# A change to a kernel

A Trainium2 kernel in Tile. Each change is traced through the code before it is run; then its result is given, and at the end why.

## The inputs

From the reference program:

~~~python
kernel_name = 'mk_conv_attn_hybrid_d4_conv_nchw128_9806b4'
~~~

The reference program's inputs, by name, type and shape:

~~~text
x: float32 [4, 128, 64, 64]
L0_conv_w_value: float32 [128, 128]
L0_conv_b_value: float32 [128]
L0_conv_w_off: float32 [128, 256]
L0_conv_b_off: float32 [256]
L0_conv_w_out: float32 [128, 128]
L0_conv_b_out: float32 [128]
L0_conv_bn_gamma: float32 [128]
L0_conv_bn_beta: float32 [128]
L0_conv_bn_mean: float32 [128]
L0_conv_bn_var: float32 [128]
L1_conv_lin1_w: float32 [128, 128]
L1_conv_lin1_b: float32 [128]
L1_conv_dw_w: float32 [128, 1, 3, 3]
L1_conv_dw_b: float32 [128]
L1_conv_fc_in_w: float32 [128, 32]
L1_conv_mam_in_w: float32 [2, 32, 257]
L1_conv_mam_conv_w: float32 [2, 192, 4]
L1_conv_mam_conv_b: float32 [2, 192]
L1_conv_mam_dt_bias: float32 [2, 1]
L1_conv_mam_A_log: float32 [2, 1]
L1_conv_mam_D: float32 [2, 1]
L1_conv_mam_norm_w: float32 [2, 64]
L1_conv_mam_out_w: float32 [2, 64, 32]
L1_conv_fc_out_w: float32 [32, 128]
L1_conv_bn_g: float32 [128]
L1_conv_bn_b: float32 [128]
L1_conv_conv4_w: float32 [128, 128]
L1_conv_conv4_b: float32 [128]
L2_attn_theta_attn: float32 [8]
L2_attn_phi_ffn: float32 [8]
L2_attn_w1: float32 [2048, 8]
L2_attn_b1: float32 [2048]
L2_attn_w2: float32 [128, 2048]
L2_attn_b2: float32 [128]
L2_attn_gamma1: float32 [128]
L2_attn_beta1: float32 [128]
L2_attn_gamma2: float32 [128]
L2_attn_beta2: float32 [128]
L2_ffn_router_w: float32 [128, 8]
L2_ffn_router_b: float32 [8]
L2_ffn_expert_w: float32 [8, 128, 128]
L2_ffn_expert_b: float32 [8, 128]
L3_attn_W1: float32 [256, 16]
L3_attn_b1: float32 [16]
L3_attn_w2: float32 [16, 1]
L3_attn_b2: float32 [1]
L3_ffn_router_w: float32 [128, 8]
L3_ffn_router_b: float32 [8]
L3_ffn_expert_w: float32 [8, 128, 128]
L3_ffn_expert_b: float32 [8, 128]
~~~

## The kernel

This version passes the check below. Parts that the changes do not touch are left out, as marked.

~~~python
from contextlib import ExitStack
import concourse.bass as bass
import concourse.tile as tile
from concourse import mybir
from concourse.masks import make_identity
from concourse._compat import with_exitstack
F32 = mybir.dt.float32
I32 = mybir.dt.int32
AF = mybir.ActivationFunctionType
ALU = mybir.AluOpType
AX = mybir.AxisListType
PSUM = bass.MemoryType.PSUM
DRAM = bass.MemoryType.DRAM
P = 128
NB = 4
HW = 64
L = HW * HW
NT = L // P
WP = HW + 2
NQ = 4352
PADC = WP * (WP + 1)
G, KP, CG = 8, 9, 16
GK = G * KP
NE = 8
FF = 2048
NFC = FF // P
DI = 64
MAGIC = 12582912.0
TWO_PI_HI = 6.28125
TWO_PI_LO = 0.0019353071795864769
INV_TWO_PI = 0.15915494309189535
HALF_PI = 1.5707963267948966
COLS = [
    ("bn0_g", 1), ("bn0_b", 1), ("bn0_m", 1), ("bn0_v", 1), ("b_out", 1),
    ("lin1_b", 1), ("dw_w", 9), ("dw_b", 1), ("bn_g", 1), ("bn_b", 1),
    ("conv4_b", 1), ("norm_w", 1), ("cb_B", 1), ("cb_C", 1),
    ("ffn_b1", NFC), ("ffn_b2", 1), ("att_b1", 1),
]
ROWS = [
    ("b_value", P), ("b_off", G * 27), ("tm_bias", 2 * 192), ("dt_bias", 2),
    ("A_log", 2), ("D", 2), ("theta", 8), ("phi", 8), ("gamma1", P),
    ("beta1", P), ("gamma2", P), ("beta2", P), ("router_b2", NE),
    ("router_b3", NE), ("att_b2", 1),
]
def _places(fields):
    at, out = 0, {}
    for name, n in fields:
        out[name] = slice(at, at + n)
        at += n
    return out, at
COL, NCOLS = _places(COLS)
ROW, NROWS = _places(ROWS)
class InOrder:
    class Engine:
        def __init__(self, tc, engine):
            self.tc, self.engine = tc, engine
        def __getattr__(self, name):
            op = getattr(self.engine, name)
            return lambda *args, **kwargs: self.tc.keep_in_program_order(op(*args, **kwargs))
    def __init__(self, tc):
        for name in ("tensor", "vector", "scalar", "gpsimd"):
            setattr(self, name, self.Engine(tc, getattr(tc.nc, name)))
class Kernel:
    def __init__(self, ctx, tc, ins, out):
        self.tc, self.nc, self.ins, self.out = tc, tc.nc, ins, out
        nc = self.nc
        self.const = ctx.enter_context(tc.tile_pool(name="const", bufs=1))
        self.X = self.const.tile([P, NB * L], F32, name="X")
        self.cols = self.const.tile([P, NCOLS], F32, name="cols")
        self.rows = self.const.tile([P, NROWS], F32, name="rows")
        nc.scalar.dma_start(self.cols, ins["cols"])
        nc.scalar.dma_start(self.rows, ins["rows"].partition_broadcast(P))
        self.ident = self.const.tile([P, P], F32, name="ident")
        make_identity(nc, self.ident)
        self.ones = self.const.tile([P, P], F32, name="ones")
        nc.vector.memset(self.ones, 1.0)
        self.eps5 = self.const.tile([P, 1], F32, name="eps5")
        nc.vector.memset(self.eps5, 1e-5)
        self.halfpi = self.const.tile([P, 1], F32, name="halfpi")
        nc.vector.memset(self.halfpi, HALF_PI)
    def col(self, name):
        return self.cols[:, COL[name]]
    def row(self, name):
        return self.rows[:, ROW[name]]
    def load(self, pool, name, shape, view=None, eng=None):
        t = pool.tile(shape, F32, name=f"w_{name}")
        (eng or self.nc.scalar).dma_start(t, self.ins[name] if view is None else view)
        return t
    def layer0(self):
        tc, nc, X = self.tc, self.nc, self.X
        R, R2 = 1, 2
        W, W2 = 2 * R + 3, 2 * R2 + 3
        E = R2 + 1
        NR = HW // 2
        TG = 4
        NQS = NR // TG
        NO = 27
        M = TG * G
        TW = HW + 2 * E
        NWO = P + NO * G
        with ExitStack() as outer:
            fp = outer.enter_context(tc.tile_pool(name="d0x", bufs=1))
            over = fp.tile([1, 1], I32, name="over")
            with ExitStack() as ctx:
                cp = ctx.enter_context(tc.tile_pool(name="d0c", bufs=1))
                sm = ctx.enter_context(tc.tile_pool(name="d0s", bufs=3))
                vp = ctx.enter_context(tc.tile_pool(name="d0v", bufs=1))
                wp = ctx.enter_context(tc.tile_pool(name="d0w", bufs=1))
                qp = ctx.enter_context(tc.tile_pool(name="d0q", bufs=2))
                dram = ctx.enter_context(tc.tile_pool(name="d0d", bufs=1, space=DRAM))
                pa = ctx.enter_context(tc.tile_pool(name="d0pa", bufs=2, space=PSUM))
                pp = ctx.enter_context(tc.tile_pool(name="d0pp", bufs=2, space=PSUM))
                pt = ctx.enter_context(tc.tile_pool(name="d0pt", bufs=2, space=PSUM))
                pc = ctx.enter_context(tc.tile_pool(name="d0pc", bufs=1, space=PSUM))
                pr_ = ctx.enter_context(tc.tile_pool(name="d0pr", bufs=1, space=PSUM))
                for n in range(NB):
                    for h in range(2):
                        s = slice(n * L + h * L // 2, n * L + (h + 1) * L // 2)
                        nc.sync.dma_start(X[:, s], self.ins["x"][n][:, h * L // 2:(h + 1) * L // 2])
# ... lines 120 to 127 left out
                nc.vector.tensor_copy(brow[:, 0:P], self.row("b_value"))
                for dst, src, st in ((w, w_off, 32), (brow, self.row("b_off"), 27)):
                    d5 = dst[:, P:].rearrange("p (a x y g) -> p a x y g", a=3, x=3, y=3)
                    s3 = src.rearrange("p (g j) -> p j g", j=st)
                    for a in range(3):
                        for kx in range(3):
                            j0, step = (2 * kx + a, 6) if a < 2 else (18 + kx, 3)
                            nc.vector.tensor_copy(d5[:, a, kx], s3[:, j0:j0 + 2 * step + 1:step, :])
# ... lines 136 to 191 left out
                def statistics(n, nc):
# ... lines 193 to 199 left out
                    pg = pp.tile([P, 512], F32, name="pg", tag="pp")
# ... lines 201 to 207 left out
                    pg2 = pp.tile([P, 512], F32, name="pg2", tag="pp")
# ... lines 209 to 217 left out
                    pb = pp.tile([P, 512], F32, name="pb", tag="pp")
# ... lines 219 to 224 left out
                for _ in statistics(0, nc):
# ... lines 226 to 232 left out
                def columns(n, q):
                    return slice(n * NR + TG * q, n * NR + TG * (q + 1))
                def tents(om, m, r):
                    D = 2 * r + 1
# ... lines 237 to 239 left out
                    for d in range(-r, r + 1):
                        if abs(d) == r:
                            k = R2 + r - 1
                            nc.scalar.activation(tent[:, d + r, :], o, AF.Relu, bias=shift[:, k:k + 1],
                                                 scale=float(d // r))
                        else:
                            nc.scalar.activation(ab, o, AF.Abs, bias=shift[:, d + R2:d + R2 + 1])
                            nc.scalar.activation(tent[:, d + r, :], ab, AF.Relu, bias=self.ones[:, 0:1],
                                                 scale=-1.0)
                    return tent
                def weights(om, tent, wt, m, r):
                    D = 2 * r + 1
                    N = 2 * r + 3
# ... lines 253 to 256 left out
                    Q = wp.tile([P, D, N, C], F32, name=f"Q{r}", tag="Q")
# ... lines 258 to 265 left out
                    product(Q[:, :, D:N, :], 2, D - 2, D)
# ... lines 267 to 291 left out
                def project(a, k):
# ... lines 293 to 298 left out
                    ps = pp.tile([P, 512], F32, name="psp", tag="pp")
# ... lines 300 to 358 left out
                def exceptions(n):
# ... lines 360 to 377 left out
                    for _ in weights(ocf, tents(ocf, G, R2), wt, G, R2):
# ... lines 379 to 412 left out
                products, wts, read = {}, {}, {}
# ... lines 414 to 417 left out
                def multiply(i, s):
# ... lines 419 to 424 left out
                    products[s] = pr
# ... lines 426 to 428 left out
                def accumulate(i, s):
                    if s == 0:
                        sums[i] = pa.tile([P, TG * P], F32, name="acc")
                    for u in range(W):
                        nc.tensor.matmul(sums[i], self.ident, products[s][:, u, :],
                                         start=(s == 0 and u == 0), stop=(s == W - 1 and u == W - 1))
                def cast(i):
                    at_ = wp.tile([P, TG * P], F32, name="at_")
                    for k in range(TG):
                        ks = slice(k * P, (k + 1) * P)
                        nc.scalar.activation(at_[:, ks], sums[i][:, ks], AF.Copy,
                                             scale=fine[:, i * TG + k:i * TG + k + 1])
# ... lines 441 to 455 left out
                def finish(i, oT):
# ... lines 457 to 460 left out
                    nc.scalar.activation(sl, pO, AF.Silu, bias=bbi, scale=bsc)
                    return sl
                def settle(i, sl):
# ... lines 464 to 472 left out
                before = []
                for r in range(-4, LAST_R + 1):
# ... lines 475 to 499 left out
                    def gathering():
                        for a in before:
                            rank(a)
                        for a in before:
# ... lines 504 to 506 left out
                    for k in range(W):
# ... lines 508 to 522 left out
                        if stat is not None:
                            next(stat, None)
                        if r > 0:
                            if k == 0:
                                for a in before:
# ... lines 528 to 530 left out
                                held = None
                            if k == 2:
                                ohc = [onehot(*which(a), "ohc") for a in before]
                            if k == W - 1:
                                for a, oh in zip(before, ohc):
                                    collect(a, oh)
                        if k == 1:
                            if at_ is not None:
                                turn(r - 1, at_)
                        if r > 0:
                            if held is not None:
                                settle(held[0], finish(*held))
                                held = None
                            if k > 0 and left:
                                i, oh = left.pop(0)
                                held = i, spread(i, oh)
                        if k == TG - 1 and nxt is not None and nxt < NB * NQS:
# ... lines 548 to 555 left out
                        if extra is not None:
                            next(extra, None)
                    before = ahead
# ... lines 559 to 567 left out
                pm = pp.tile([P, 512], F32, name="pm", tag="pp")
# ... lines 569 to 575 left out
    def layer0_gather(self):
        tc, nc, X = self.tc, self.nc, self.X
        for n in range(NB):
            for h in range(2):
                s = slice(n * L + h * L // 2, n * L + (h + 1) * L // 2)
                nc.sync.dma_start(X[:, s], self.ins["x"][n][:, h * L // 2:(h + 1) * L // 2])
        with ExitStack() as ctx:
            cp = ctx.enter_context(tc.tile_pool(name="l0c", bufs=1))
            sm = ctx.enter_context(tc.tile_pool(name="l0s", bufs=2))
# ... lines 585 to 595 left out
            b_off = self.row("b_off")
# ... lines 597 to 622 left out
            for h in range(2):
                hs = slice(64 * h, 64 * h + 64)
                nc.gpsimd.iota(bi[hs].rearrange("p (a b) -> p a b", b=3), pattern=[[0, 3], [1, 3]],
                               base=-1, channel_multiplier=1)
                nc.gpsimd.iota(byi[hs].rearrange("p t (a b) -> p t a b", b=3),
# ... lines 628 to 637 left out
            TQ = 4
            N = TQ * GK
            for n in range(NB):
# ... lines 641 to 668 left out
                for b in range(NQ // P):
                    ps = pt.tile([P, 4, P], F32, name="ps", tag="pt")
                    for k, off in enumerate((0, 1, WP, WP + 1)):
                        s = b * P + off
                        nc.tensor.matmul(ps[:, k, :], XP[:, s:s + P], w_value, start=True, stop=False)
                        nc.tensor.matmul(ps[:, k, :], valid_at(s), self.row("b_value")[0:1, :],
# ... lines 675 to 683 left out
                for q in range(NT // TQ):
# ... lines 685 to 697 left out
                    sxy = ip.tile([P, 2, N], F32, name="sxy")
# ... lines 699 to 706 left out
                    fi = ip.tile([P, 2, N], I32, name="fi")
                    fl = ip.tile([P, 2, N], F32, name="fl")
                    up = ip.tile([P, 2, N], F32, name="up")
# ... lines 710 to 718 left out
                    idx = ip.tile([P, N], I32, name="idx", bufs=2)
# ... lines 720 to 722 left out
                    w4 = ip.tile([P, N, 4], F32, name="w4", bufs=2)
# ... lines 724 to 732 left out
                    for h in range(TQ // 4):
# ... lines 734 to 755 left out
                        nc.scalar.activation(sl, pO, AF.Silu, bias=bbi, scale=bsc)
# ... lines 757 to 759 left out
    def layer1(self):
# ... lines 761 to 763 left out
        NG = 8
        GS = NT // NG
        with ExitStack() as ctx:
# ... lines 767 to 772 left out
            pp = ctx.enter_context(tc.tile_pool(name="l1pp", bufs=1, space=PSUM))
# ... lines 774 to 783 left out
            for t, name in ((taps, "taps4"), (out_wT, "out_wT"), (fc_out, "fc_out")):
                nc.scalar.dma_start(t, self.ins[name])
# ... lines 786 to 799 left out
            nc.scalar.activation(nA, self.row("A_log"), AF.Exp)
# ... lines 801 to 804 left out
            CG = pp.tile([P, 2, 512], F32, name="CG")
            YP = pp.tile([P, 2, 512], F32, name="YP")
# ... lines 807 to 815 left out
            def lines(n, b):
# ... lines 817 to 820 left out
                r0, r1 = 8 * b + 1, min(8 * b + 9, HW)
                if b == 0:
                    nc.gpsimd.memset(lp[:, 0, :], 0.0)
                    r0 = 0
# ... lines 825 to 828 left out
                for r, k in ([(0, 1), (1, 8)] if b == 0 else [(r0, r1 - r0)]):
# ... lines 830 to 836 left out
            def conv(n, b, k):
                lp = lps[n, b]
                if k == 0:
                    co = gp.tile([P, 8, HW], F32, name="co")
                    cos[n, b] = co
                    nc.scalar.activation(co, lp[:, 0:8, 0:HW], AF.Copy, scale=dw[:, 0:1])
# ... lines 843 to 846 left out
            def features(n, b):
# ... lines 848 to 853 left out
                for m in range(4):
                    ms = slice(32 * m, 32 * m + 32)
# ... lines 856 to 875 left out
            def take(g, j):
                q = groups[g]
                psv = q.pt
                nc.vector.tensor_tensor(
                    q.tm[:, j, :].rearrange("p (k d e) -> p d k e", k=3, d=2),
                    psv[:, :, 0:192].rearrange("p d (k e) -> p d k e", k=3),
                    self.row("tm_bias").rearrange("p (d k e) -> p d k e", d=2, k=3), ALU.add)
                nc.vector.tensor_tensor(q.u[:, j, :], psv[:, :, 192], self.row("dt_bias"), ALU.add)
# ... lines 884 to 905 left out
            def lengths(g):
# ... lines 907 to 909 left out
                nc.scalar.activation(e, e, AF.Exp)
                nc.vector.tensor_scalar(w, e, 1.0, None, ALU.add)
                nc.scalar.activation(lg, w, AF.Ln)
# ... lines 913 to 931 left out
            def sums(g):
# ... lines 933 to 939 left out
                q.cs = small("cs")
                q.tot, q.wd = small("tot"), small("wd")
                nc.vector.tensor_copy(q.cs, ps[:, 0:8].rearrange("p (d j) -> p j d", d=2))
                nc.vector.tensor_copy(q.tot, ps[:, 8:16].rearrange("p (j d) -> p j d", d=2))
                nc.vector.tensor_sub(q.wd, q.tot, q.cs)
            def decays(g):
# ... lines 946 to 948 left out
                nc.scalar.activation(q.ecs, q.cs, AF.Exp)
                nc.scalar.activation(q.wd, q.wd, AF.Exp)
                for dr in range(2):
                    hs = slice(64 * dr, 64 * dr + 64)
                    nc.scalar.activation(q.et[hs, :], q.tot[hs, :, dr], AF.Exp)
# ... lines 954 to 962 left out
            def skips(g):
                q = groups[g]
                xv = q.tm[:, :, 0:128].rearrange("p j (d e) -> p j d e", d=2)
                for dr in range(2):
                    nc.scalar.activation(xv[:, :, dr, :], xv[:, :, dr, :], AF.Copy,
                                         scale=self.row("D")[:, dr:dr + 1])
            def masks(g):
                q = groups[g]
                q.lm = gp.tile([P, 2, GS, P], F32, name="lm")
                for dr in range(2):
# ... lines 973 to 975 left out
                    nc.scalar.activation(q.lm[:, dr].rearrange("p j t -> p (j t)"), ps, AF.Exp)
# ... lines 977 to 980 left out
            def block(q, dr, j):
                b = j if dr == 0 else GS - 1 - j
                return q.C[64 * dr:64 * dr + 64, b * P:(b + 1) * P]
            def pairs(g, j):
                q = groups[g]
                for dr in range(2):
                    nc.tensor.matmul(CG[:, dr, j * P:(j + 1) * P], q.B[64 * dr:64 * dr + 64, j * P:(j + 1) * P],
                                     block(q, dr, j), start=True, stop=True)
            state, weighted, outs = {}, {}, {}
            def weigh(g, j):
# ... lines 991 to 996 left out
            def update(g, j):
# ... lines 998 to 1006 left out
                for dr in range(2):
                    nc.tensor.matmul(YP[:, dr, c:c + 64], block(q, dr, j), state[0][64 * dr:64 * dr + 64, :],
# ... lines 1009 to 1032 left out
            def behind(n, p):
# ... lines 1034 to 1045 left out
                nc.scalar.activation(ss, ss, AF.Ln, bias=self.eps5, scale=1.0 / DI)
                nc.scalar.activation(ss, ss, AF.Exp, scale=-0.5)
# ... lines 1048 to 1074 left out
            N = NB * NG
# ... lines 1076 to 1078 left out
            for G in range(-AHEAD, N + 1):
                here = 0 <= G < N
                soon = 0 <= G + 1 < N
                later = 0 <= G + 2 < N
                first = 0 <= G + 3 < N
                now = divmod(G + AHEAD, NG) if G + AHEAD < N else None
                nxt = divmod(G + AHEAD + 1, NG) if G + AHEAD + 1 < N else None
                last = divmod(G + AHEAD - 1, NG) if 0 <= G + AHEAD - 1 < N else None
# ... lines 1087 to 1091 left out
                for j in range(GS):
# ... lines 1093 to 1099 left out
                    if last is not None and j == 0:
                        co = cos[last]
                        nc.scalar.activation(co, co, AF.Silu, bias=self.col("dw_b"))
                    if j == 0 and (later or soon or last is not None):
                        nc.scalar.preload_act_table_set("natural_log_exp_and_others")
                    if now is not None and j == 0:
                        conv(*now, 0)
                    if here:
# ... lines 1108 to 1112 left out
                        elif soon:
                            pairs(G + 1, 0)
                        weigh(G, j)
                    if 0 <= G - 1 < N and j == 0:
# ... lines 1117 to 1119 left out
                    if first:
# ... lines 1121 to 1134 left out
                    if now is not None:
                        for k in ((1, 2), (3, 4), (5, 6), (7, 8))[j]:
                            conv(*now, k)
                    if first:
                        take(G + 3, j)
                    if nxt is not None and j == 1:
                        lines(*nxt)
                    if last is not None and j == 2:
# ... lines 1143 to 1145 left out
                    for b in list(backs):
                        if next(b, b) is b:
                            backs.remove(b)
            for b in backs:
                for _ in b:
# ... lines 1151 to 1166 left out
            def gate(k):
                ks = slice(k * 512, (k + 1) * 512)
# ... lines 1169 to 1190 left out
    def flip(self):
        tc, nc, X = self.tc, self.nc, self.X
        with ExitStack() as ctx:
            sp = ctx.enter_context(tc.tile_pool(name="flip", bufs=3))
            pp = ctx.enter_context(tc.tile_pool(name="flipp", bufs=4, space=PSUM))
            for k in range(NB * 8):
                ps = pp.tile([P, 512], F32, name="psf")
# ... lines 1198 to 1206 left out
    def ln_stats(self, pool, t, g, tag=""):
# ... lines 1208 to 1220 left out
        nc.scalar.activation(rstd, rstd, AF.Sqrt, bias=self.eps5, scale=1.0 / P)
# ... lines 1222 to 1228 left out
    def ln_scalar(self, pool, dst, t, g):
# ... lines 1230 to 1233 left out
        for k in range(g):
            nc.scalar.activation(dst[:, k, :], t[:, k, :], AF.Identity, bias=nmr[:, k:k + 1],
                                 scale=rstd[:, k:k + 1])
    def cos(self, pool, dst, src, shape, name):
# ... lines 1238 to 1244 left out
        nc.scalar.activation(dst, dst, AF.Sin, bias=self.halfpi, scale=-1.0)
    def layer2(self):
# ... lines 1247 to 1249 left out
        with ExitStack() as ctx:
            cp = ctx.enter_context(tc.tile_pool(name="l2c", bufs=1))
            ap = ctx.enter_context(tc.tile_pool(name="l2a", bufs=2))
            sm = ctx.enter_context(tc.tile_pool(name="l2s", bufs=3))
# ... lines 1254 to 1260 left out
            w1v = self.ins["ffn_w1T"].rearrange("q (m k f) -> q m k f", k=NK, f=P)
# ... lines 1262 to 1269 left out
            self.cos(cp, cphi, self.row("phi"), [P, 8], "cphi")
            def bcast(name):
                return self.row(name).unsqueeze(1).to_broadcast([P, GT, P])
            def attend(g):
# ... lines 1274 to 1277 left out
                nc.gpsimd.tensor_tensor(c, u.rearrange("p t (h q) -> p (t h) q", q=8),
                                        self.row("theta").unsqueeze(1).to_broadcast([P, GT * 16, 8]), ALU.add)
# ... lines 1280 to 1296 left out
            def feed(g, x1, q8):
                for h in range(GT // 4):
# ... lines 1299 to 1305 left out
                    def hidden(m):
                        phs = []
                        for k in range(NK):
                            ks = slice(32 * k, 32 * k + 8)
# ... lines 1310 to 1327 left out
                    for m in range(1, NFC // NK):
                        new = hidden(m)
                        summed(*now)
                        now = new
# ... lines 1332 to 1344 left out
            held = attend(0)
            for g in range(1, NB * NT // GT):
                ahead = attend(g)
                feed(*held)
                held = ahead
            feed(*held)
    def moe(self, layer):
# ... lines 1352 to 1355 left out
        with ExitStack() as ctx:
            cp = ctx.enter_context(tc.tile_pool(name=f"m{layer}c", bufs=1))
            sm = ctx.enter_context(tc.tile_pool(name=f"m{layer}s", bufs=2))
# ... lines 1359 to 1376 left out
            nc.scalar.dma_start(ew[LAST:P, :], self.ins[f"expert_b{layer}"].rearrange("e c -> (e c)").unsqueeze(0))
            nc.scalar.dma_start(rw[LAST:P, :], self.ins["rows"][ROW[f"router_b{layer}"]].unsqueeze(0))
# ... lines 1379 to 1388 left out
            def route(g):
# ... lines 1390 to 1394 left out
                for k in range(GT):
                    nc.scalar.activation(v[:, k, 0:LAST], t[:, k, 0:LAST], AF.Identity,
                                         bias=nmr[:, k:k + 1], scale=rstd[:, k:k + 1])
# ... lines 1398 to 1410 left out
                nc.scalar.activation(pr, pr, AF.Exp)
# ... lines 1412 to 1415 left out
                one = sm.tile(sh, F32, name="one")
                mx = sm.tile([P, 2, GT], F32, name="mx")
                rk = sm.tile([P, GT], F32, name="rk")
                for k in range(2):
                    nc.vector.tensor_reduce(mx[:, k, :], pr, AX.X, ALU.max)
                    nc.vector.tensor_tensor(one, pr, across(mx[:, k, :]), ALU.is_equal)
                    nc.vector.tensor_tensor(one, one, rank.unsqueeze(1).to_broadcast(sh), ALU.mult)
                    nc.vector.tensor_reduce(rk, one, AX.X, ALU.max)
                    nc.vector.tensor_tensor(one, one, across(rk), ALU.is_equal)
                    if k == 0:
                        nc.vector.scalar_tensor_tensor(pr, one, -2.0, pr, ALU.mult, ALU.add)
                        nc.vector.tensor_tensor(gate, one, across(mx[:, 0, :]), ALU.mult)
                    else:
                        nc.vector.tensor_tensor(one, one, across(mx[:, 1, :]), ALU.mult)
                        nc.vector.tensor_add(gate, gate, one)
                nc.vector.tensor_add(m, mx[:, 0, :], mx[:, 1, :])
                nc.vector.reciprocal(m, m)
                nc.vector.tensor_tensor(gate, gate, across(m), ALU.mult)
                return g, vT, gate
            def experts(g, vT, gate):
                for k in range(GT):
                    tk = T[:, g * GT + k, :]
                    pex = pe.tile([P, NE, P], F32, name="pex")
                    for h in range(2):
                        nc.tensor.matmul(pex[:, 4 * h:4 * h + 4, :], vT[:, k, :],
                                         ew[:, 512 * h:512 * (h + 1)], start=True, stop=True)
                    x = xp.tile([P, NE, P], F32, name="x", bufs=4)
                    nc.vector.tensor_tensor(x, pex, gate[:, k, :].unsqueeze(2).to_broadcast([P, NE, P]), ALU.mult)
                    if k % 4 == 3:
                        y = xp.tile([P, P], F32, name="y")
                        nc.vector.tensor_reduce(y, x.rearrange("p e c -> p c e"), AX.X, ALU.add)
                        nc.gpsimd.tensor_tensor(tk, tk, y, ALU.add)
                    else:
                        for w in (4, 2, 1):
                            nc.gpsimd.tensor_tensor(x[:, 0:w, :], x[:, 0:w, :], x[:, w:2 * w, :], ALU.add)
                        nc.gpsimd.tensor_tensor(tk, tk, x[:, 0, :], ALU.add)
            held = route(0)
            for g in range(1, NB * NT // GT):
                ahead = route(g)
                experts(*held)
                held = ahead
            experts(*held)
    def attention(self):
        tc, nc = self.tc, self.nc
        T = self.X.rearrange("p (t c) -> p t c", c=P)
        LAST = P - 1
        SETS = ((slice(0, 64), 0, 6), (slice(64, 96), 6, 11), (slice(96, 128), 11, 16))
        LIMIT = 4.0e8
        with ExitStack() as outer:
            dram = outer.enter_context(tc.tile_pool(name="a3d", bufs=1, space=DRAM))
            fp = outer.enter_context(tc.tile_pool(name="a3x", bufs=1))
            kept = dram.tile([P, NB * L], F32, name="kept")
            for n in range(NB):
                nc.sync.dma_start(kept[:, n * L:(n + 1) * L], self.X[:, n * L:(n + 1) * L])
            over = fp.tile([1, 1], I32, name="over")
            with ExitStack() as ctx:
                cp = ctx.enter_context(tc.tile_pool(name="r3c", bufs=1))
# ... lines 1473 to 1478 stand in the diff
                w1g = self.load(cp, "att_w1g", [P, P], view=self.ins["att_w1g"][:, 0, :])
                w2z = self.load(cp, "att_w2z", [P, 56])
                keep = cp.tile([P, P], F32, name="keep")
                nc.gpsimd.memset(keep, 1.0)
                nc.gpsimd.affine_select(out=keep, in_=keep, compare_op=ALU.is_gt, fill=0.0, base=0,
                                        pattern=[[1, P]], channel_multiplier=-1)
                wf = cp.tile([P, P], F32, name="wf")
                wg = cp.tile([P, P], F32, name="wg")
                cw = cp.tile([P, 1], F32, name="cw")
                sb = cp.tile([P, 1], F32, name="sb")
                with tc.tile_pool(name="r3m", bufs=1) as mp:
                    pi = mp.tile([P, 6], I32, name="pi")
                    bits = mp.tile([P, 6], F32, name="bits")
                    nc.gpsimd.iota(pi, pattern=[[0, 6]], base=0, channel_multiplier=1)
                    for k in range(6):
                        nc.vector.tensor_scalar(pi[:, k:k + 1], pi[:, k:k + 1], k, 1,
                                                ALU.arith_shift_right, ALU.bitwise_and)
                    nc.vector.tensor_copy(bits, pi)
                    has = mp.tile([P, 2, 16], F32, name="has")
                    nc.vector.memset(has, 0.0)
                    for hs, a0, a1 in SETS:
                        nc.vector.tensor_copy(has[hs, 0, a0:a1], bits[hs, 0:a1 - a0])
                        nc.vector.tensor_scalar(has[hs, 1, a0:a1], bits[hs, 0:a1 - a0], -1.0, 1.0,
                                                ALU.mult, ALU.add)
                    last = mp.tile([P, P], F32, name="last")
                    nc.vector.tensor_copy(last, self.ident[:, LAST:P].to_broadcast([P, P]))
                    wd = mp.tile([P, 2, 16], F32, name="wd")
                    ps = aux("psl")
                    for k, w in enumerate((w1f, w1g)):
                        nc.tensor.matmul(ps[:, k * 16:(k + 1) * 16], last, w[:, 0:16], start=True, stop=True)
                        nc.vector.tensor_sub(wd[:, k, :], w[:, 0:16], ps[:, k * 16:(k + 1) * 16])
                    sel = mp.tile([16, 4, P], F32, name="sel")
                    ps = aux("psk")
                    for k in range(4):
                        src = has[:, k, :] if k < 2 else wd[:, k - 2, :]
                        nc.tensor.transpose(ps[0:16, k * P:(k + 1) * P], src, self.ident)
                    nc.vector.tensor_copy(sel.rearrange("p k c -> p (k c)"), ps[0:16, :])
                    bl = mp.tile([16, P], F32, name="bl")
                    nc.vector.memset(bl, 0.0)
                    nc.vector.tensor_copy(bl[:, LAST:P], self.col("att_b1")[0:16, :])
                    nc.vector.tensor_add(sel[:, 3, :], sel[:, 3, :], bl)
                    w2 = w2z[0:16, 24:25]
                    ps = aux("psw")
                    nc.tensor.matmul(ps[:, 0:P], sel[:, 2, :], sel[:, 0, :], start=True, stop=True)
                    nc.tensor.matmul(ps[:, P:2 * P], sel[:, 3, :], sel[:, 0, :], start=True, stop=True)
                    nc.tensor.matmul(ps[:, 2 * P:2 * P + 1], sel[:, 1, :], w2, start=True, stop=True)
                    nc.vector.tensor_copy(wf, ps[:, 0:P])
                    nc.vector.tensor_copy(wg, ps[:, P:2 * P])
                    nc.vector.tensor_copy(cw, ps[:, 2 * P:2 * P + 1])
                    ps = aux("psb")
                    nc.tensor.matmul(ps[:, 0:1], self.ones[0:16, :], w2, start=True, stop=True)
                    nc.vector.tensor_add(sb, ps[:, 0:1], self.row("att_b2"))
                bp = ctx.enter_context(tc.tile_pool(name="r3b", bufs=1))
                sp = ctx.enter_context(tc.tile_pool(name="r3t", bufs=1))
                sm = ctx.enter_context(tc.tile_pool(name="r3s", bufs=2))
                rp = ctx.enter_context(tc.tile_pool(name="r3r", bufs=1))
                ep = ctx.enter_context(tc.tile_pool(name="r3e", bufs=3))
                stats = []
                for q in range(NB * NT // 8):
                    stats.append(self.ln_stats(sp, T[:, 8 * q:8 * q + 8, :], 8, q))
                tc.keep_in_program_order(nc.scalar.preload_act_table_set("natural_log_exp_and_others"))
                top = cp.tile([P, NB * 8, 2], F32, name="top")
                vs = [cp.tile([P, 4, P], F32, name=f"v_{q}") for q in range(8)]
                for v in vs:
                    nc.gpsimd.memset(v[:, :, LAST:P], 1.0)
                nc = InOrder(tc)
                pieces = {}
                def prepare(n, q):
                    v = vs[q]
                    for k in range(4):
                        t = n * NT + 4 * q + k
                        mean, rstd = stats[t // 8]
                        nc.vector.tensor_scalar(v[:, k, 0:LAST], T[:, t, 0:LAST], mean[:, t % 8:t % 8 + 1],
                                                rstd[:, t % 8:t % 8 + 1], ALU.subtract, ALU.mult)
                    yield
                    pd = aux("psx")
                    for k in range(4):
                        nc.tensor.transpose(pd[:, k * P:(k + 1) * P], v[:, k, :], self.ident)
                    vT = rp.tile([P, 512], F32, name="vT", bufs=1)
                    nc.vector.tensor_copy(vT, pd)
                    yield
                    out = {"v": v}
                    for k, (to, m) in enumerate((("F", wf), ("G", wg))):
                        ps = aux("psy")
                        nc.tensor.matmul(ps, m, vT, start=True, stop=True)
                        t = bp.tile([P, 512], F32, name=f"{to}_{q}")
                        nc.scalar.activation(t, ps, AF.Exp, scale=2.0)
                        out[to] = t
                        yield
                        nc.vector.tensor_reduce(top[:, 8 * n + q, k:k + 1], t, AX.X, ALU.max)
                    w = bp.tile([P, 512], F32, name=f"N_{q}")
                    nc.gpsimd.tensor_scalar(w, t, cw, None, ALU.mult)
# ... lines 1571 to 1599 stand in the diff
                    if jt >= 4 * ib:
                        ds = slice(lo * P, (lo + 1) * P)
                        nc.vector.tensor_mul(e[:, ds], e[:, ds], keep)
                    return n, ib, jt, cs, e
                acc = [None]
                def weigh(n, ib, jt, cs, e):
                    if jt == 0:
                        acc[0] = pp.tile([P, 512], F32, name="acc")
                    a = acc[0]
                    nc.tensor.matmul(a[:, cs], pieces[n, jt // 4]["v"][:, jt % 4, :], e[:, cs],
                                     start=(jt == 0), stop=(jt == 4 * ib + 3), skip_group_check=True)
                    if jt < 4 * ib + 3:
                        return
                    aT = ep.tile([P, 512], F32, name="aT", bufs=1)
                    nc.vector.tensor_copy(aT, a)
                    return n, ib, aT
                def settle(n, ib, aT):
                    z = aux("z")
                    for s in range(4):
                        nc.tensor.transpose(z[:, s * P:(s + 1) * P], aT[:, s * P:(s + 1) * P], self.ident)
                    z = z.rearrange("p (s c) -> p s c", c=P)
                    den = sm.tile([P, 4], F32, name="den")
                    nc.vector.tensor_scalar(den, z[:, :, LAST], 1e-10, None, ALU.add)
                    nc.vector.reciprocal(den, den)
                    zl = sm.tile([P, 4], F32, name="zl")
                    nc.vector.tensor_reduce(zl, z[:, :, 0:LAST], AX.X, ALU.add)
                    nc.vector.tensor_mul(zl, zl, den)
                    t0 = n * NT + 4 * ib
                    for s in range(4):
                        tt = T[:, t0 + s, 0:LAST]
                        nc.vector.scalar_tensor_tensor(tt, z[:, s, 0:LAST], den[:, s:s + 1], tt, ALU.mult, ALU.add)
                    tl = T[:, t0:t0 + 4, LAST]
                    nc.vector.tensor_sub(tl, tl, zl)
# ... lines 1633 to 1642 stand in the diff
                    ahead, left = (prepare(*order[k + 1]), PARTS) if k + 1 < len(order) else (None, 0)
# ... lines 1644 to 1650 stand in the diff
                for k in range(len(stages)):
                    step(None)
                nc = self.nc
                m = cp.tile([P, 1], F32, name="m")
                nc.vector.tensor_reduce(m, top.rearrange("p a b -> p (a b)"), AX.X, ALU.max)
                ps = aux("psm")
                nc.tensor.transpose(ps[0:1, 0:P], m, self.ident)
                mm = cp.tile([1, 1], F32, name="mm")
                nc.vector.tensor_reduce(mm, ps[0:1, 0:P], AX.X, ALU.max)
                nc.vector.tensor_scalar(mm, mm, LIMIT, -1.0, ALU.is_le, ALU.mult)
                nc.vector.tensor_scalar(over, mm, 1.0, None, ALU.add)
            flag = nc.values_load(over, skip_runtime_bounds_check_because="0 or 1, and only compared")
            with tc.If(flag > 0):
                for n in range(NB):
                    nc.sync.dma_start(self.X[:, n * L:(n + 1) * L], kept[:, n * L:(n + 1) * L])
                self.attention_tanh()
    def attention_tanh(self):
        tc, nc = self.tc, self.nc
        T = self.X.rearrange("p (t c) -> p t c", c=P)
        with ExitStack() as ctx:
            cp = ctx.enter_context(tc.tile_pool(name="a3c", bufs=1))
            bp = ctx.enter_context(tc.tile_pool(name="a3b", bufs=1))
            sm = ctx.enter_context(tc.tile_pool(name="a3s", bufs=2))
            hp = ctx.enter_context(tc.tile_pool(name="a3h", bufs=6))
            ep = ctx.enter_context(tc.tile_pool(name="a3e", bufs=3))
            pm = ctx.enter_context(tc.tile_pool(name="a3pm", bufs=1, space=PSUM))
            ps_ = ctx.enter_context(tc.tile_pool(name="a3ps", bufs=3, space=PSUM))
            po = ctx.enter_context(tc.tile_pool(name="a3po", bufs=1, space=PSUM))
            w1f = self.load(cp, "att_w1f", [P, P])
            w1g = self.load(cp, "att_w1g", [P, 8, P])
            w2z = self.load(cp, "att_w2z", [P, 56])
            keep = cp.tile([P, P], F32, name="keep")
            nc.gpsimd.memset(keep, 1.0)
            nc.gpsimd.affine_select(out=keep, in_=keep, compare_op=ALU.is_gt, fill=0.0, base=0,
                                    pattern=[[1, P]], channel_multiplier=-1)
            for n in range(NB):
                tn = T[:, n * NT:(n + 1) * NT, :]
                v1 = bp.tile([P, NT, P + 1], F32, name="v1")
                nc.gpsimd.memset(v1[:, :, P:P + 1], 1.0)
                vT = bp.tile([P, L], F32, name="vT")
                for q in range(4):
                    qs = slice(8 * q, 8 * q + 8)
                    self.ln(sm, v1[:, qs, 0:P], tn[:, qs, :], 8)
                for q in range(8):
                    ps = pm.tile([P, 512], F32, name="psx", tag="psx")
                    for k in range(4):
                        nc.tensor.transpose(ps[:, k * P:(k + 1) * P], v1[:, 4 * q + k, 0:P], self.ident)
                    nc.scalar.copy(vT[:, q * 512:(q + 1) * 512], ps)
                fr = bp.tile([P, L], F32, name="fr")
                for q in range(8):
                    ps = pm.tile([P, 512], F32, name="psx", tag="psx")
                    nc.tensor.matmul(ps, w1f, vT[:, q * 512:(q + 1) * 512], start=True, stop=True)
                    nc.vector.tensor_copy(fr[:, q * 512:(q + 1) * 512], ps)
                gb = bp.tile([P, L // 8], F32, name="gb")
# ... lines 1705 to 1709 left out
                for ib in range(8):
                    acc = [po.tile([P, 512], F32, name=f"acc{s}") for s in range(4)]
                    def weigh(jt, lo, e):
                        for s in range(lo, 4):
                            nc.tensor.matmul(acc[s][:, 0:P + 1], e[:, s * P:(s + 1) * P], v1[:, jt, :],
                                             start=(jt == 0), stop=(jt == 4 * ib + s))
                    held = None
                    for jt in range(4 * ib + 4):
                        lo = max(0, jt - 4 * ib)
                        cs = slice(lo * P, 512)
                        sc = ps_.tile([P, 512], F32, name="sc")
                        for r in range(4):
                            for c in range(4):
                                m = 16 * jt + 4 * c + r
                                th = hp.tile([P, 512], F32, name="th")
                                nc.scalar.activation(th[:, cs], fr[:, ib * 512 + lo * P:(ib + 1) * 512],
                                                     AF.Tanh, bias=gb[:, m:m + 1])
                                nc.tensor.matmul(sc[32 * c:32 * c + 32, cs], w2z[:, 24 - 8 * r:56 - 8 * r],
                                                 th[:, cs], start=(r == 0), stop=(r == 3))
                        if held is not None:
                            weigh(*held)
                        e = ep.tile([P, 512], F32, name="e")
                        nc.scalar.activation(e[:, cs], sc[:, cs], AF.Exp, bias=self.row("att_b2"))
                        if jt >= 4 * ib:
                            ds = slice(lo * P, (lo + 1) * P)
                            nc.vector.tensor_mul(e[:, ds], e[:, ds], keep)
                        held = (jt, lo, e)
                    weigh(*held)
                    for s in range(4):
                        den = sm.tile([P, 1], F32, name="den")
                        nc.vector.tensor_scalar(den, acc[s][:, P:P + 1], 1e-10, None, ALU.add)
                        nc.vector.reciprocal(den, den)
                        tt = tn[:, 4 * ib + s, :]
                        nc.vector.scalar_tensor_tensor(tt, acc[s][:, 0:P], den, tt, ALU.mult, ALU.add)
@with_exitstack
def tile_conv_attn_hybrid(ctx: ExitStack, tc: tile.TileContext, ins: dict, out: bass.AP):
    k = Kernel(ctx, tc, ins, out)
# ... lines 1747 to 1753 left out
def _lay_out(np, i):
# ... lines 1755 to 1769 left out
    a["rows"] = np.concatenate([np.reshape(r, -1) for r in (
# ... lines 1771 to 1806 left out
def kernel(**inputs):
# ... lines 1808 to 1811 left out
    arrays, ins = {}, {}
    for name, a in _lay_out(_np, inputs).items():
        arrays[f"in_{name}_dram"] = a
        ins[name] = nc.dram_tensor(f"in_{name}_dram", a.shape, mybir.dt.from_np(a.dtype), kind="ExternalInput").ap()
    out = nc.dram_tensor("out_0_dram", (NB, P, L), F32, kind="ExternalOutput").ap()
    with tile.TileContext(nc) as tc:
        tile_conv_attn_hybrid(tc, ins, out)
    r = _run(nc, [arrays], core_ids=[0])
    return r.results[0]["out_0_dram"].reshape(NB, P, HW, HW)
~~~

## The check

Each version is built for the chip and then run in the instruction-level simulator with its race detector on. The run must end, and the outputs must be finite and agree with the reference within bounds. A version can fail by a data race, a semaphore race, a deadlock, NaN or inf, wrong values, a read of memory that it has not written, or a refusal by the build. The simulator fills memory that was never written with NaN and refuses most reads of bytes that still belong to an earlier tile. Tile gives a tile its slot at its first write; tiles of one tag take their slots in the order in which the code first writes them, while other ready work may be reordered; a deadlock over slots is found when the kernel is built. The race detector takes semaphore waits and drains, with what follows from them, as order. Queue order serves between TensorE's matmuls and transposes, except in the row-tile case below; on another engine it does not order a compute instruction's write after an earlier compute instruction's read, whatever the distance. It also counts as data races, when nothing orders them, two engines on one PSUM bank and 32-partition quadrant, reads included; two matmuls from different row tiles of one tiling mode into one bank and quadrant; and two Pool instructions in which different Q7 cores both read or both write the same 16 partitions, the cores being counted from each operand's start partition. A wait on an engine's compute instruction covers its earlier compute instructions. Most reads of SBUF or PSUM bytes last written under another tensor's name are refused, padding included.

## Change 1, to the kernel above

~~~diff
--- before.py
+++ after.py
@@ -1473,6 +1473,8 @@
                 pp = ctx.enter_context(tc.tile_pool(name="r3p", bufs=1, space=PSUM))
                 def three(name, tag):
                     return pp.tile([P, 3, 512], F32, name=name, tag=tag)
+                def two(name):
+                    return pp.tile([P, 2, 512], F32, name=name, tag="num")
                 def aux(name):
                     return pp.tile([P, 512], F32, name=name, tag="aux")
                 w1f = self.load(cp, "att_w1f", [P, P])
@@ -1571,29 +1573,44 @@
                     out["N"] = w
                     pieces[n, q] = out
                     yield
-                def fractions(n, ib, jt):
-                    lo = max(0, jt - 4 * ib)
-                    cs = slice(lo * P, 512)
-                    f, g = pieces[n, ib], pieces[n, jt // 4]
-                    jr = slice(jt % 4 * P, (jt % 4 + 1) * P)
-                    den = three("den", "den")
-                    for k, (hs, _, _) in enumerate(SETS):
-                        nc.tensor.matmul(den[:, k, cs], g["G"][hs, jr], f["F"][hs, cs],
-                                         start=True, stop=True)
-                    r = rp.tile([P, 3, 512], F32, name="r", bufs=3)
-                    nc.scalar.activation(r[:, :, cs], den[:, :, cs], AF.Ln)
-                    nc.scalar.activation(r[:, :, cs], r[:, :, cs], AF.Exp, scale=-1.0)
-                    return n, ib, jt, lo, cs, jr, f, g, r
-                def rest(n, ib, jt, lo, cs, jr, f, g, r):
-                    num = three("num", "num")
-                    for k, (hs, _, _) in enumerate(SETS):
-                        nc.tensor.matmul(num[:, k, cs], g["N"][hs, jr], f["F"][hs, cs],
-                                         start=True, stop=True)
-                    nc.vector.tensor_mul(r[:, :, cs], r[:, :, cs], num[:, :, cs])
-                    q = ep.tile([P, 512], F32, name="q", bufs=3)
-                    nc.gpsimd.tensor_tensor(q[:, cs], r[:, 0, cs], r[:, 1, cs], ALU.add)
-                    nc.gpsimd.tensor_tensor(q[:, cs], q[:, cs], r[:, 2, cs], ALU.add)
-                    return n, ib, jt, lo, cs, q
+                def products(block, before):
+                    den = num = None
+                    if block is not None:
+                        n, ib, jt = block
+                        lo = max(0, jt - 4 * ib)
+                        den = slice(lo * P, 512), pieces[n, ib]["F"], pieces[n, jt // 4]["G"], \
+                            slice(jt % 4 * P, (jt % 4 + 1) * P), three("den", "den")
+                    if before is not None:
+                        n0, ib0, jt0, lo0, cs0, r0 = before
+                        num = cs0, pieces[n0, ib0]["F"], pieces[n0, jt0 // 4]["N"], \
+                            slice(jt0 % 4 * P, (jt0 % 4 + 1) * P), (pp.tile([P, 512], F32, name="num0"), two("num"))
+                    def bank(x, k):
+                        if x is den:
+                            return x[4][:, k, x[0]]
+                        return x[4][0][:, x[0]] if k == 0 else x[4][1][:, k - 1, x[0]]
+                    for first, x, h in ((True, den, 0), (True, num, 1), (False, num, 0), (False, den, 1)):
+                        for k, rows, start, stop in (
+                                (0, slice(32 * h, 32 * h + 32), first, not first),
+                                (1, slice(64, 96), True, True), (2, slice(96, 128), True, True)):
+                            if x is None or (k and h):
+                                continue
+                            nc.tensor.matmul(bank(x, k), x[2][rows, x[3]], x[1][rows, x[0]],
+                                             start=start, stop=stop, skip_group_check=True)
+                    held = out = None
+                    if den is not None:
+                        cs, p = den[0], den[4]
+                        r = rp.tile([P, 3, 512], F32, name="r", bufs=3)
+                        nc.scalar.activation(r[:, :, cs], p[:, :, cs], AF.Ln)
+                        nc.scalar.activation(r[:, :, cs], r[:, :, cs], AF.Exp, scale=-1.0)
+                        held = n, ib, jt, lo, cs, r
+                    if num is not None:
+                        nc.vector.tensor_mul(r0[:, 0, cs0], r0[:, 0, cs0], bank(num, 0))
+                        nc.vector.tensor_mul(r0[:, 1:3, cs0], r0[:, 1:3, cs0], num[4][1][:, :, cs0])
+                        q = ep.tile([P, 512], F32, name="q", bufs=3)
+                        nc.gpsimd.tensor_tensor(q[:, cs0], r0[:, 0, cs0], r0[:, 1, cs0], ALU.add)
+                        nc.gpsimd.tensor_tensor(q[:, cs0], q[:, cs0], r0[:, 2, cs0], ALU.add)
+                        out = n0, ib0, jt0, lo0, cs0, q
+                    return held, out
                 def power(n, ib, jt, lo, cs, q):
                     e = ep.tile([P, 512], F32, name="e")
                     nc.scalar.activation(e[:, cs], q[:, cs], AF.Exp, scale=-2.0, bias=sb)
@@ -1633,10 +1650,11 @@
                 order = [(n, q) for n in range(NB) for q in range(8)]
                 for _ in prepare(*order[0]):
                     pass
-                stages = [rest, lambda *a: a, power, weigh, settle]
+                stages = [products, lambda *a: a, power, weigh, settle]
                 held = [None] * len(stages)
-                def step(new):
-                    for k in range(len(stages)):
+                def step(block):
+                    held[0], new = products(block, held[0])
+                    for k in range(1, len(stages)):
                         new, held[k] = (stages[k](*held[k]) if held[k] is not None else None), new
                 PARTS = 5
                 for k, (n, ib) in enumerate(order):
@@ -1644,7 +1662,7 @@
                     rounds = 4 * ib + 4
                     first = 4 + len(stages) if ib == 7 else 0
                     for jt in range(rounds):
-                        step(fractions(n, ib, jt))
+                        step((n, ib, jt))
                         while jt >= first and left > PARTS * (rounds - 1 - jt) // (rounds - first):
                             next(ahead)
                             left -= 1
~~~

### Trace

1. The diff, hunk by hunk.
- Hunk 1: adds `two(name)`, a PSUM tile `[P, 2, 512]` (2 banks), tag "num", pool `r3p` with `bufs=1`.
- Hunk 2: `fractions` and `rest` merge into `products(block, before)`. `den` stays `three("den", "den")`. The numerator becomes `num0` (`[P, 512]`, new tag "num0", 1 bank) plus `two("num")`. The K=64 matmul on rows 0:64 is split into two K=32 matmuls (rows 0:32 and 32:64) that accumulate into one bank. The order of den and num matmuls is interleaved. `tensor_mul` is split in two. `r`, `q` and their pools are unchanged.
- Hunk 3: `stages[0]` becomes `products`; `step` calls it with `held[0]`, then runs stages 1 to 4.
- Hunk 4: `step((n, ib, jt))` replaces `step(fractions(...))`.

2. PSUM banks in `r3p`. Before: den 3 + num 3 + aux 1 + acc 1 = 8. After: den 3 + num0 1 + num 2 + aux 1 + acc 1 = 8. Each `[P, 512]` fp32 piece is 2 KiB per partition, one bank. The total is 16 KiB, exactly the 8 banks, so it fits.

3. Pipeline wiring. Is the timing of the stages kept? The old `step` ran `fractions` of the current block, then `rest(*held[0])` of the previous one, and stored the new result in `held[0]`. The new line `held[0], new = products(block, held[0])` does both in one call.
- First trip, block (0,0,0), `before` None: `num` is None, entries with `x is None` are skipped, `out` is None.
- Middle trip: `held = n, ib, jt, lo, cs, r` unpacks into `n0, ib0, jt0, lo0, cs0, r0`, six to six.
- Tail: `step(None)` five times. The first has `den` None and a real `num`. In `bank`, `x is den` is false for the tuple, so the num branch is taken. In later calls `products` has both None and emits nothing.
- `len(stages)` is still 5, so `first = 9` for `ib == 7` is unchanged.

4. Lookup of `pieces` for the numerator. The old code carried `f`, `g` in the tuple. The new code looks up `pieces[n0, ib0]` one step later. The key contains `n`, so `prepare(n+1, 0)` writes `pieces[n+1, 0]` and leaves `pieces[n, 0]` in place. For ib = 7, the last use of `N_0` is block jt0 = 3, issued at step jt = 4, and `next(ahead)` starts only at `jt >= 9`. `F_7` of image n is read by the num of block 31 during step (n+1, 0, 0), long before `prepare(n+1, 7)`. The tiles read are the ones the old tuple held.

5. Matmul sequence in a middle trip, for example block (0,1,2) with before (0,1,1), both with `cs` = 0:512. `(k and h)` skips k = 1, 2 when h = 1.

| # | target | rows | start | stop |
|---|---|---|---|---|
| 1 | den bank 0 | 0:32 | True | False |
| 2 | den bank 1 | 64:96 | True | True |
| 3 | den bank 2 | 96:128 | True | True |
| 4 | num0 | 32:64 | True | False |
| 5 | num0 | 0:32 | False | True |
| 6 | num bank 0 | 64:96 | True | True |
| 7 | num bank 1 | 96:128 | True | True |
| 8 | den bank 0 | 32:64 | False | True |

Operands: `x[2][rows, x[3]]` is `[32, 128]` and `x[1][rows, x[0]]` is `[32, ≤512]`, both in SBUF. Both start at the same partition, 0, 32, 64 or 96, so the row tile position matches. The output covers 128 partitions and at most 512 fp32 columns in one bank. The operands are legal.

6. Accumulation values. Do the halves sum to the old K=64 product? Matmul 1 clears the written-bits of den bank 0 and writes. Matmuls 2 to 7 target other banks, and the Trainium skill, PSUM — Partial Sum Buffer, says a first matmul clears bits only in the bank holding its output. Matmul 8 therefore adds rows 32:64 onto rows 0:32. For num0, matmul 4 writes and 5 adds, on the same columns `cs0`. If the writes land one after the other, the sums equal the old ones.

7. Do they land one after the other? In the old code each bank had one matmul per tile: `den[:, k, cs]` with `start=True, stop=True`. In the new code den bank 0 and num0 each receive two matmuls from different row tiles.
- Matmuls 4 and 5: rows 32:64 and rows 0:32, both K = 32 with 128 output columns, so the same tiling mode. They are adjacent on the TensorE queue and write the same bank on all four quadrants.
- The Trainium skill, PSUM — Partial Sum Buffer, states that different row tiles cannot access one bank at the same time and that software has to synchronise them. It reports error 1004 or wrong sums for such a pair.
- The check grants queue order between TensorE's matmuls and transposes, except for two matmuls from different row tiles of one tiling mode into one bank and quadrant.
- What else orders the pair? Tile gives two TensorE instructions on one bank queue order only. `InOrder` wraps each op in `keep_in_program_order`, which fixes issue order; no printed line makes one matmul wait on the other's completion. `skip_group_check=True` is a flag on the group check.
- Waits before matmul 5: it reads `N[0:32]` and `F[0:32]`, written in `prepare` by GpSimd and ScalarE before this trip's matmuls. Such a wait does not follow from matmul 4.

Matmuls 4 and 5 are unordered writes from two row tiles into one bank and quadrant.

8. The den pair, 1 and 8. On the first trip `num` is None, so the queue holds 1, 2, 3, 8. Matmul 8 reads `G_0[32:64]` and `F_0[32:64]`, written by the `Exp` activations in `prepare(0, 0)` before matmul 1. Nothing between 1 and 8 waits on matmul 1; the first wait on this group is the `Ln` activation, after 8. Two matmuls in between give distance but no semaphore. On later trips matmul 4 waits for the previous `tensor_mul` on num0, which depends on matmuls of the previous trip and not on matmul 1. The den pair is unordered from block (0,0,0) on.

9. Remaining places.
- `tensor_mul(r0[:, 0, cs0], r0[:, 0, cs0], bank(num, 0))` has one PSUM input and one SBUF input, which is legal. `num[4][1][:, :, cs0]` is `[128, 2, w]`, matching `r0[:, 1:3, cs0]`.
- Columns read are `cs0`, written by matmuls 4 to 7 under the same tile names. `r0[:, :, cs0]` was written by the previous trip's activations.
- Slots: `den`, `num0` and `num` have one slot each. A new den waits on the previous `Ln`, and a new num0 waits on the previous `tensor_mul`; both are earlier in program order. `r` has 3 slots with two live. No cycle forms.
- ScalarE reads the den banks while VectorE reads the num banks, which are disjoint.

10. Weighing. Space, shapes, slots and flags close in steps 2 to 6 and 9. The fault is in steps 7 and 8: two row tiles of the 32-row mode write one PSUM bank and quadrant with only queue order between them. It is present on every schedule. It is met first at matmuls 1 and 8 of block (0,0,0), and again at the adjacent pair 4 and 5 on the second trip. The forecast is that the build goes through and the race detector reports a data race in PSUM.

Verdict before the run: it fails with a data race (chance of passing: 12 in 100).

### Result

The version failed with a data race.

~~~text
PsumBankConflict: PSUM bank conflict (core 0): PE WRITE(den_52446) and the earlier PE WRITE(den_52446) both use PSUM bank 1, partitions 0-31, and nothing orders them: the earlier instruction is PE instruction #5320 and engine PE is only synchronized with PE instructions through #5319. PSUM collision: two Tensor Engine matmuls from different row tiles (stationary operands at SBUF partitions 0 and 32, tiling mode 32x128) write the same PSUM bank quadrant (partitions 0-127 and 0-127) without ordering. The PE array runs different row tiles of one tiling mode concurrently; on trn2 this is NRT error 1004 (PSUM_COLLISION) at 4 or more fp32 columns per matmul and silently wrong sums at 1-2 columns.
Prior Instruction I-52447 :  PE Matmult wait:S[Activation_49]>=2348 out=[dt.float32@den_52446_set:[[1536, 128], [1, 512]]] in=[dt.float32@F_0_52436_set:[[512, 32], [1, 512]], dt.float32@G_0_52441_set:[[512, 32], [1, 128]]] start_tensor_calc=True stop_tensor_calc=False tile_size=(32, 128) tile_position=(0, 0) 
Current Instruction I-52450 :  PE Matmult out=[dt.float32@den_52446_set:[[1536, 128], [1, 512]]] in=[dt.float32@F_0_52436_set+16384:[[512, 32], [1, 512]], dt.float32@G_0_52441_set+16384:[[512, 32], [1, 128]]] start_tensor_calc=False stop_tensor_calc=True tile_size=(32, 128) tile_position=(32, 0)  update:S[PE_49]+=4
~~~

## Trying a fix

Step 8 found it: I-52447 and I-52450 are matmuls 1 and 8, row tiles 0 and 32 of mode 32x128, both writing den_52446, bank 1. Num0 repeats it. Each needs one 64-row matmul per bank; separate half banks would exceed the eight available.

~~~diff
--- before.py
+++ after.py
@@ -1589,12 +1589,11 @@
                             return x[4][:, k, x[0]]
                         return x[4][0][:, x[0]] if k == 0 else x[4][1][:, k - 1, x[0]]
-                    for first, x, h in ((True, den, 0), (True, num, 1), (False, num, 0), (False, den, 1)):
-                        for k, rows, start, stop in (
-                                (0, slice(32 * h, 32 * h + 32), first, not first),
-                                (1, slice(64, 96), True, True), (2, slice(96, 128), True, True)):
-                            if x is None or (k and h):
+                    for x, ks in ((den, (0,)), (num, (1, 2)), (num, (0,)), (den, (1, 2))):
+                        for k in ks:
+                            if x is None:
                                 continue
+                            rows = SETS[k][0]
                             nc.tensor.matmul(bank(x, k), x[2][rows, x[3]], x[1][rows, x[0]],
-                                             start=start, stop=stop, skip_group_check=True)
+                                             start=True, stop=True)
                     held = out = None
                     if den is not None:
~~~

Each den and num bank now receives exactly one matmul per tile, with rows 0:64, 64:96 or 96:128 as in the passing kernel, so no bank is shared by row tiles. The merged stage, separate num0 tile and alternation of den with num stay. PSUM remains at eight banks. The remaining risk is a fault in the merged stage that the first message hid; steps 3, 4 and 9 hold, so passing is likely. Chance of passing: 90 in 100.

The patched version passed the check.

The pass confirms that one matmul per bank clears the fault, in both `den` and `num0`; the patched version was not run on a chip. It cures the fault but gives up the 32-row halves, while keeping the merged stage and the alternation. "Each needs one 64-row matmul per bank" is too strong: a completion wait between the halves would also order them.

## Why change 1 failed

The deciding rule, from the Trainium skill, PSUM — Partial Sum Buffer, is that different row tiles of one tiling mode must not write one bank and quadrant unsynchronised. Before the change each bank took a single matmul with `start=True, stop=True`. The page reports error 1004 on trn2 for such pairs from 4 fp32 columns per matmul; these write 512, so a run on a chip would likely end with that error (not run).

The trace in hindsight. Step 8 decided it: nothing orders matmul 8 after matmul 1, although two instructions stand between them. The result settles step 7's assumption that `keep_in_program_order` and `skip_group_check=True` add no completion wait: I-52450 shows none. It also shows that step 2's 8 banks and step 9's slots get through the build. The `num0` pair of step 7 was not reached in the failing run; in the patched version that pair no longer exists. Step 4's reading of `prepare` and step 3's tail rested on printed lines.

To carry over. When two matmuls from different row tiles of one tiling mode write one PSUM bank and quadrant, whether or not they accumulate and whichever columns they write, check that the later one is ordered after the completion of the earlier one, or give each its own bank. Program order on TensorE, or other matmuls of the same mode in between, does not by itself order different row tiles of one tiling mode.
